# A change to a kernel

A Trainium2 kernel in raw Bass. Each change is traced through the code before it is run; then its result is given, and at the end why.

## The inputs

From the reference program:

~~~python
kernel_name = 'mk_seq_postln_d1_jaxref_r4_151869'
_drawn_inputs = setup_inputs
def setup_inputs(seed: int=0):
    np.random.seed(seed)
    _w = jnp.asarray
    def _L0_attn_setup():
        import jax, jax.numpy as jnp
        import numpy as np
        D = 512
        HQ = 16
        HKV = 4
        HEAD_DIM = D // HQ
        REP = HQ // HKV
        key = jax.random.key(seed)
        kx, kq, kk, kv, ko = jax.random.split(key, 5)
        B, S = (2, 512)
        scale = 1.0 / np.sqrt(D)
        return {'x': jax.random.normal(kx, (B, S, D), dtype=jnp.float32), 'Wq': jax.random.normal(kq, (D, HQ * HEAD_DIM), dtype=jnp.float32) * scale, 'Wk': jax.random.normal(kk, (D, HKV * HEAD_DIM), dtype=jnp.float32) * scale, 'Wv': jax.random.normal(kv, (D, HKV * HEAD_DIM), dtype=jnp.float32) * scale, 'Wo': jax.random.normal(ko, (D, D), dtype=jnp.float32) * scale}
    _L0_attn_in = _L0_attn_setup()
    def _L0_ffn_setup():
        import jax, jax.numpy as jnp
        import numpy as np
        QMAX = 127.0
        QMIN = -128.0
        key = jax.random.key(seed)
        k1, k2, k3 = jax.random.split(key, 3)
        B, N, D, O = (4, 1024, 512, 512)
        x = jax.random.normal(k1, (B, N, D), dtype=jnp.float32)
        weight = jax.random.normal(k2, (O, D), dtype=jnp.float32)
        bias = jax.random.normal(k3, (O,), dtype=jnp.float32)
        return {'x': x, 'weight': weight, 'bias': bias}
    _L0_ffn_in = _L0_ffn_setup()
    _d = {'L0_attn_x': _L0_attn_in['x'], 'L0_attn_Wq': _L0_attn_in['Wq'], 'L0_attn_Wk': _L0_attn_in['Wk'], 'L0_attn_Wv': _L0_attn_in['Wv'], 'L0_attn_Wo': _L0_attn_in['Wo'], 'L0_ffn_weight': _L0_ffn_in['weight'], 'L0_ffn_bias': _L0_ffn_in['bias']}
    _x0 = _d['L0_attn_x']
    _d['L0_attn_x'] = jax.random.normal(jax.random.fold_in(jax.random.key(seed), 1), (8, 512, 512), dtype=_x0.dtype)
    del _x0
    return _d
def setup_inputs(seed=0):
    import zlib
    import numpy as np
    out = dict(_drawn_inputs(seed))
    spreads = {}
    factors = {}
    for name, (base, spread) in spreads.items():
        noise = np.random.default_rng([zlib.crc32(name.encode()), seed]).standard_normal(out[name].shape)
        drawn = base * np.exp(spread * noise) if base else spread * noise
        out[name] = jnp.asarray(drawn.astype(out[name].dtype))
    for name, factor in factors.items():
        out[name] = (out[name] * factor).astype(out[name].dtype)
    return out
~~~

## The kernel

This version passes the check below. Parts that the changes do not touch are left out, as marked.

~~~python
from contextlib import ExitStack
import concourse.bass as bass
from concourse import mybir
F32 = mybir.dt.float32
F32R = mybir.dt.float32r
BF16 = mybir.dt.bfloat16
F16 = mybir.dt.float16
ALU = mybir.AluOpType
ACT = mybir.ActivationFunctionType
AX_X = mybir.AxisListType.X
P = 128
HEAD = 32
NKV = 4
# ... lines 14 to 16 left out
FREE = 1
ROUND = 12582912.0
HALF_BITS = 0x4200
HALF_AT, HALF_STEP = 3.0, 512.0
K, Q0, V, VT, Q1, Q2, Q3 = 4, 5, 6, 7, 8, 9, 10
FRONT = 11
SPLIT_AT = {0: 0, 1: 1, 2: 2, 3: 3, K: 4, Q0: 5, Q1: 6, Q2: 7, Q3: 8}
SPLITS = 9
Q_JOB = (Q0, Q1, Q2, Q3)
# ... lines 26 to 32 stand in the diff
    front_act={Q3: 3, 0: 6, 1: 10, 2: 12, 3: 14, K: 21, Q0: 26, V: 32, VT: 34, Q1: 37, Q2: 50},
    front_dve={Q3: 3, 0: 7, 1: 11, 2: 13, 3: 15, K: 22, Q0: 28, Q1: 39, Q2: 50},
    sums_pe=(7, 23, 37, 52),
    inv_act=(7, 24, 38, 53),
# ... lines 37 to 43 stand in the diff
    o_hi_act=(11, 16, 34, 45),
    o_lo_dve=(12, 21, 34, 46),
    wo_pe=((14, 16), (26, 27, 28), (39, 40), (49, 50)),
    load_sp=(14, 16, 36, 45),
    res1_dve=(16, 28, 40, 51),
    stats1_dve=(18, 29, 41, 52),
    rstd1_pool=(19, 30, 43, 54),
    norm1_act=(19, 31, 43, 54),
    maxx_dve=(21, 32, 43, 55),
    round_act=(21, 33, 45, 57),
    xq_pe=(23, 35, 46, 58),
    xq_act=(23, 35, 46, 58),
    add_bias_dve=(22, 35, 45, 57),
    ffn_pe=(24, 36, 47, 60),
    rescale_dve=(24, 36, 47, 60),
    res2_dve=(24, 36, 48, 61),
    stats2_dve=(25, 36, 48, 62),
    rstd2_pool=(26, 36, 52, 63),
    norm2_act=(29, 44, 52, 63))
FIRST = dict(
    front_pe={Q3: (0, 1, 2, 3), 0: (6,), 1: (10,), 2: (12,), 3: (16,), K: (18, 19, 20), Q0: (23, 25), V: (29, 31,
        32), VT: (34,), Q1: (37, 39, 40), Q2: (43, 44, 47, 48)},
    front_act={Q3: 3, 0: 7, 1: 10, 2: 12, 3: 15, K: 20, Q0: 26, V: 32, VT: 34, Q1: 39, Q2: 49},
    front_dve={Q3: 4, 0: 9, 1: 11, 2: 13, 3: 16, K: 21, Q0: 27, Q1: 41, Q2: 49},
    sums_pe=(14, 22, 35, 51),
    inv_act=(15, 22, 35, 50),
# ... lines 70 to 76 stand in the diff
LAST = dict(
    front_pe={Q3: (0, 1)},
    front_act={Q3: 2},
    front_dve={Q3: 4},
    sums_pe=(7, 22, 38, 55),
    inv_act=(7, 22, 39, 55),
# ... lines 83 to 89 stand in the diff
    o_hi_act=(10, 20, 32, 40),
    o_lo_dve=(12, 22, 36, 47),
    wo_pe=((13, 14, 16), (26, 27, 28), (39, 40), (50, 51, 52)),
    load_sp=(18, 24, 42, 50),
    res1_dve=(16, 28, 41, 52),
    stats1_dve=(17, 29, 41, 52),
    rstd1_pool=(18, 31, 42, 55),
    norm1_act=(20, 32, 43, 55),
    maxx_dve=(20, 32, 43, 57),
    round_act=(21, 33, 45, 57),
    xq_pe=(22, 35, 46, 59),
    xq_act=(22, 35, 46, 59),
    add_bias_dve=(22, 34, 47, 57),
    ffn_pe=(24, 36, 47, 61),
    rescale_dve=(24, 36, 48, 61),
    res2_dve=(25, 37, 49, 62),
    stats2_dve=(26, 37, 55, 62),
    rstd2_pool=(29, 42, 57, 62),
    norm2_act=(29, 43, 57, 63))
def plan_of(front, tail):
    return MIDDLE if front and tail else FIRST if front else LAST
WO_HI_ACT = (6, 8, 10, 13)
WO_LO_DVE = (9, 11, 12, 14)
PREPARE_DVE = 15
SPREAD_SCALES = 23
WEIGHT_T_PE = (26, 34, 42, 47)
LAST_HI_ACT = (37, 44, 60)
LAST_LO_DVE = (39, 47, 61)
# ... lines 118 to 122 left out
def attention_ffn_kernel(nc, x, wq, wk, wv, wo, w_ffn, bias_ffn, out):
    B, S, D = x.shape
    KC = D // P
    QT = S // P
    GROUPS = D // (NKV * HEAD)
    STEPS = GROUPS * QT
    UNITS = STEPS * NKV
# ... lines 130 to 134 left out
    PASSES = 3 * KC
    assert (D, S, GROUPS, QT, KC) == (512, 512, 4, 4, 4) and B % 2 == 0
    with ExitStack() as ctx:
        def sb(name, shape, dt=F32):
            return ctx.enter_context(nc.sbuf_tensor(name, shape, dt))
        def bank(name, n=1):
            return ctx.enter_context(nc.psum_tensor(name, [P, n, 512], F32))
        def sem(name):
            return ctx.enter_context(nc.semaphore(name))
        ident = sb("ident", [P, P])
        ident_half = sb("ident_half", [P, P], F16)
        ones = sb("ones", [P, P])
        wq_hi, wq_lo = (sb(f"wq_{h}", [P, KC, GROUPS, P], F32R) for h in ("hi", "lo"))
        wkv_hi, wkv_lo = (sb(f"wkv_{h}", [P, KC, 2, P], F32R) for h in ("hi", "lo"))
        wo_hi, wo_lo = (sb(f"wo_{h}", [P, GROUPS, D], F32R) for h in ("hi", "lo"))
        w_int = sb("w_int", [P, KC, D], BF16)
        w_scale = sb("w_scale", [P, D])
        bias = sb("bias", [P, D])
        x_tok = sb("x_tok", [P, QT, D])
        x_hi, x_lo = (sb(f"x_{h}", [P, KC, S], F32R) for h in ("hi", "lo"))
        q_parts = sb("q_parts", [P, 2, S])
        k_parts = sb("k_parts", [P, 2, S])
        q_stack = sb("q_stack", [P, GROUPS, NKV, S], F32R)
        k_stack = sb("k_stack", [P, 2, NKV, S], F32R)
        v_tok = sb("v_tok", [P, 2, QT, P])
        row_max = sb("row_max", [P, 2, NKV * QT])
        neg_max = sb("neg_max", [NKV * QT, 2, P])
# ... lines 162 to 168 stand in the diff
        mv1, mv2 = sb("mv1", [P, QT, 2]), sb("mv2", [P, QT, 2])
        rs1, rs2 = sb("rs1", [P, QT, 4]), sb("rs2", [P, QT, 4])
        small = sb("small", [P, 3])
        stack_mark = sb("stack_mark", [P, 3])
        freed_mark = sb("freed_mark", [P, 6])
        x_scale = sb("x_scale", [P, QT, 3])
        w_stat = x_scale[:].rearrange("p t n -> p (t n)").rearrange("p (n c) -> p n c", c=KC)
        s_bank, st_bank = bank("s_bank", 2), bank("st_bank", 2)
        o_bank, z_bank, front_bank, tail_bank = (bank(n)[:, 0, :] for n in ("o_bank", "z_bank", "front_bank", "tail_bank"))
        y_sb, xn_sb, z_sb, u_sb = (sb(n, [P, D]) for n in ("y_sb", "xn_sb", "z_sb", "u_sb"))
        xq_sb = sb("xq_sb", [P, KC, P], BF16)
        one_set = dict(y=y_sb[:], xn=xn_sb[:], z=z_sb[:], u=u_sb[:], xq=xq_sb[:], bank=tail_bank)
        last_sets = [dict(y=x_tok[:, t, :], xn=probs[:, 0, t, :], z=probs[:, 1, t, :], u=probs[:, 2, t, :],
                          xq=probs[:, 3, t, 0:D // 2].bitcast(BF16).rearrange("p (c t) -> p c t", c=KC),
                          bank=(front_bank, s_bank[:, 0, :], s_bank[:, 1, :], tail_bank)[t]) for t in range(QT)]
        first_bank = {0: front_bank, 1: tail_bank, 2: s_bank[:, 0, :], 3: s_bank[:, 1, :], K: st_bank[:, 0, :],
                      Q0: st_bank[:, 1, :], V: o_bank, VT: front_bank, Q1: tail_bank, Q2: o_bank}
        first_parts = {V: probs[:, 2, 0:1, :], Q1: probs[:, 2, 1:3, :], Q2: probs[:, 3, 0:2, :]}
        wq_raw, wkv_raw, wo_raw, wf_raw = probs[:, 0], probs[:, 1], o_norm[:, 0], o_norm[:, 1]
        consts_set, ident_set = sem("consts_set"), sem("ident_set")
        wq_in, wo_in, wf_in, bias_in = (sem(n) for n in ("wq_in", "wo_in", "wf_in", "bias_in"))
        wkv_in = (sem("wk_in"), sem("wv_in"))
        wkv_hi_done, wkv_lo_done, wq_hi_done, wq_lo_done = (sem(n) for n in ("wkv_hi_done", "wkv_lo_done", "wq_hi_done", "wq_lo_done"))
        wo_hi_done, wo_lo_done = sem("wo_hi_done"), sem("wo_lo_done")
        w_max_done, w_stat_done, w_diag_done, w_bcast = (sem(n) for n in ("w_max_done", "w_stat_done", "w_diag_done", "w_bcast"))
        w_rounded, w_clipped, w_t_done, w_t_read = (sem(n) for n in ("w_rounded", "w_clipped", "w_t_done", "w_t_read"))
        x_tok_in = [sem(f"x_tok_in{n}") for n in range(QT)]
        front_done, front_hi, front_lo = sem("front_done"), sem("front_hi"), sem("front_lo")
        q_stacked = [sem(f"q_stacked{i}") for i in range(GROUPS)]
        k_stacked = sem("k_stacked")
        first_k_stacked = [sem(f"first_k_stacked{j}") for j in range(NKV)]
        first_q_stacked = [sem(f"first_q_stacked{j}") for j in range(NKV)]
        first_q2_stacked = sem("first_q2_stacked")
# ... lines 202 to 208 stand in the diff
        last_hi_done, last_lo_done = sem("last_hi_done"), sem("last_lo_done")
        x_res_in, y_done, mv1_done, mv2_done = (sem(n) for n in ("x_res_in", "y_done", "mv1_done", "mv2_done"))
        rs1_done, rs2_done = sem("rs1_done"), sem("rs2_done")
        xn_done, xmax_done, xsc_done, xinv_done = sem("xn_done"), sem("xmax_done"), sem("xsc_done"), sem("xinv_done")
        xb_done, round_done, xqt_done, xqt_read = sem("xb_done"), sem("round_done"), sem("xqt_done"), sem("xqt_read")
        ffn_done, u_done, z2_done = (sem(n) for n in ("ffn_done", "u_done", "z2_done"))
        out_done, out_stored = sem("out_done"), sem("out_stored")
        def wait(eng, s, value):
            if not (isinstance(value, int) and value <= 0):
                eng.wait_ge(s, value)
        def leads_of(b, p, u):
            if isinstance(b, int) and b == 0 and u < LEAD - FIRST_LEAD:
                places = (FIRST_LEAD + 2 * u, FIRST_LEAD + 2 * u + 1)
            elif is_last(b) and u + LEAD >= UNITS:
# ... lines 223 to 225 left out
            for place in places:
                over, n = divmod(place, UNITS)
                yield b + over, (p + over) % 2, n // (QT * NKV), n // QT % NKV, n % QT
        def before(b, p, i):
            return (b, p, i - 1) if i else (b - 1, 1 - p, GROUPS - 1)
        def buffers(b, t):
            return last_sets[t] if isinstance(b, int) and b == B - 1 else one_set
        def is_last(b):
            return isinstance(b, int) and b == B - 1
        def stack_heads(eng, heads, dst, parts, done):
            for j in heads:
                for r, part in enumerate(parts):
                    eng.dma_start(dst[r * HEAD:(r + 1) * HEAD, j, :].bitcast(F32),
                                  part[j * HEAD:(j + 1) * HEAD, :]).then_inc(done, 16)
        def first_stack_k(eng, j):
            eng.wait_ge(front_lo, SPLIT_AT[K] + 1)
            hi, lo = k_parts[:, 0, :], k_parts[:, 1, :]
            stack_heads(eng, (j,), k_stack[:, 0, :, :], (hi, lo, hi), first_k_stacked[j])
        def first_stack_q(eng, j):
            eng.wait_ge(front_lo, SPLIT_AT[Q0] + 1)
# ... lines 246 to 249 left out
        def _(pe):
# ... lines 251 to 276 left out
            def front_in_turn(b, f, part, parts):
                if part == 0:
                    if f in (VT, Q1):
                        wait(pe, front_hi, b * FRONT + f)
                    else:
                        wait(pe, front_lo, b * SPLITS + (SPLIT_AT[Q0] + 1 if f == V else SPLIT_AT[f]))
                    if isinstance(b, int) and b == 0:
                        pe.wait_ge(wq_lo_done, GROUPS)
                front_job(b, f, front_bank, k_parts, share(part, parts) if f >= K and f != VT else range(PASSES))
            def scores(b, p, i, j, qt):
                if qt == 0 and isinstance(b, int) and b == 0 and i == 0:
# ... lines 288 to 293 left out
                wait(pe, max_done, b * UNITS + (i * NKV + j) * QT + qt - 1)
                nc.tensor.matmul(s_bank[:, qt % 2, :], q_stack[0:STACK, i, j, qt * P:(qt + 1) * P],
                                 k_stack[0:STACK, p, j, :], start=True, stop=True).then_inc(s_done, 1)
            def scores_t(b, p, u):
# ... lines 298 to 300 left out
                wait(pe, exp_done, b * UNITS + u - 1)
                nc.tensor.matmul(st_bank[:, j % 2, :], k_stack[0:STACK_M, p, j, kt * P:(kt + 1) * P],
                                 q_stack[0:STACK_M, i, j, :], start=True, stop=True).then_inc(st_done, 1)
            def pv(b, p, s):
                i, kt = divmod(s, QT)
                if s == 0:
                    pe.wait_ge(front_hi, b * FRONT + VT + 1)
# ... lines 308 to 314 stand in the diff
                    last = nc.tensor.matmul(o_bank[rows, :], v_tok[:, p, kt, rows], probs[:, kt, j, :],
                                            start=(kt == 0), stop=(kt == QT - 1), skip_group_check=True)
                last.then_inc(pv_done, 1)
# ... lines 318 to 323 stand in the diff
                    for j in range(NKV):
                        last = nc.tensor.matmul(z_bank[j * HEAD:(j + 1) * HEAD, :], ones[:, 0:HEAD], addend[:, j, :],
# ... lines 326 to 339 stand in the diff
                    last.then_inc(wo_done, 1)
            def last_out_proj(t, first, end):
                if first == 0:
                    if t == 0:
                        pe.wait_ge(front_lo, B * SPLITS)
# ... lines 345 to 351 stand in the diff
                last = passes(last_sets[t]["bank"], part_of(x_hi), part_of(x_lo), lambda g: wo_hi[:, g, :],
                              lambda g: wo_lo[:, g, :], range(3 * first, 3 * end))
                if end == GROUPS:
                    last.then_inc(wo_done, 1)
            def xq_transpose(b, t):
# ... lines 357 to 359 left out
                for c in range(KC):
                    last = nc.tensor.transpose(w["bank"].bitcast(F16)[:, c * P:(c + 1) * P], low[:, c * P:(c + 1) * P],
                                               ident_half[:])
                last.then_inc(xqt_done, 1)
            def ffn(b, t):
                w = buffers(b, t)
                pe.wait_ge(xqt_read, b * QT + t + 1)
                for c in range(KC):
                    last = nc.tensor.matmul(w["bank"], w["xq"][:, c, :], w_int[:, c, :], start=(c == 0), stop=(c == KC - 1))
                last.then_inc(ffn_done, 1)
            def spread_scales():
                pe.wait_ge(ident_set, 3)
                pe.wait_ge(w_diag_done, KC)
                for o in range(KC):
# ... lines 374 to 376 left out
            def weight_transpose(c):
                if c == 0:
                    pe.wait_ge(w_clipped, KC)
                pe.wait_ge(w_t_read, c + 1)
                for o in range(KC):
                    last = nc.tensor.transpose(tail_bank[:, o * P:(o + 1) * P], wf_raw[:, o, c * P:(c + 1) * P], ident[:])
                last.then_inc(w_t_done, 1)
            def segment(b, p, front, tail):
                plan = plan_of(front, tail)
                for u in range(UNITS):
                    s, j = divmod(u, NKV)
# ... lines 388 to 397 stand in the diff
                            gb, _, gi = before(b, p, i)
                            sums(gb, gi)
                    if u in plan["max_pe"]:
                        i = plan["max_pe"].index(u) + 1
                        if i < GROUPS or front:
                            max_t(b + i // GROUPS, i % GROUPS)
                    for f, units in plan["front_pe"].items():
                        if u in units and (front or f == Q3):
                            front_in_turn(b if f == Q3 else b + 1, f, units.index(u), len(units))
                    for t in range(QT):
                        if tail and u == plan["xq_pe"][t]:
                            xq_transpose(b - 1, t)
                        if tail and u == plan["ffn_pe"][t]:
                            ffn(b - 1, t)
                        if tail and u in plan["wo_pe"][t]:
                            out_proj(b - 1, t, plan["wo_pe"][t].index(u), len(plan["wo_pe"][t]))
# ... lines 414 to 420 left out
            for f in range(K):
                front_job(0, f, first_bank[f], None)
            pe.wait_ge(front_lo, K)
            pe.wait_ge(wkv_lo_done, 1)
            front_job(0, K, first_bank[K], None)
            pe.wait_ge(wq_lo_done, 1)
            front_job(0, Q0, first_bank[Q0], None)
            pe.wait_ge(wkv_lo_done, 2)
            front_job(0, V, first_bank[V], None)
            pe.wait_ge(front_hi, V + 1)
            front_job(0, VT, first_bank[VT], first_parts[V])
            pe.wait_ge(wq_lo_done, 2)
            front_job(0, Q1, first_bank[Q1], None)
            pe.wait_ge(wq_lo_done, 3)
            for n in range(FIRST_LEAD):
                scores(0, 0, 0, n // QT, n % QT)
                if n in FIRST_Q2_AFTER:
                    front_job(0, Q2, first_bank[Q2], None, share(FIRST_Q2_AFTER.index(n), len(FIRST_Q2_AFTER)))
            max_t(0, 0)
            segment(0, 0, front=True, tail=False)
            with pe.Fori(1, B - 2, 2) as b:
# ... lines 442 to 448 stand in the diff
            last_out_proj(QT - 1, 0, 3)
            for t in range(QT):
                last_out_proj(t, 3, 4)
            for step, t in LAST_TAIL:
                if step == "xqt":
# ... lines 454 to 457 left out
        def _(act):
            def front_part(b, p, f, source, parts):
                act.wait_ge(front_done, b * FRONT + f + 1)
                if f < K:
                    last = nc.scalar.copy(x_hi[:, :, f * P:(f + 1) * P], source.rearrange("p (c t) -> p c t", c=KC))
                elif f == V:
                    last = nc.scalar.copy(parts[:, 0, :], source)
                elif f == VT:
# ... lines 466 to 469 left out
            def front_in_turn(b, p, f):
                if f in Q_JOB:
                    n = Q_JOB.index(f)
                    wait(act, q_stacked[n - 1], (b + (n > 0)) * STACKED)
                if f == K:
                    wait(act, k_stacked, b * STACKED)
                if f == V:
                    act.wait_ge(k_stacked, (b + 1) * STACKED)
                front_part(b, p, f, front_bank, k_parts if f in (K, V) else q_parts)
            def first_front(f):
                front_part(0, 0, f, first_bank[f], first_parts.get(f, k_parts if f == K else q_parts))
# ... lines 481 to 487 left out
            def last_split_hi(i):
                act.wait_ge(norm_done, (B - 1) * GROUPS + i + 1)
                act.wait_ge(front_done, B * FRONT)
                nc.scalar.copy(x_hi[:, i, :], o_norm[:, 1, i, :]).then_inc(last_hi_done, 1)
            def exp(b, u):
                i, kt, j = u // (QT * NKV), u // NKV % QT, u % NKV
                if j == 0:
                    wait(act, pv_done, b * STEPS + u // NKV - 3)
                    wait(act, sum_done, (b * GROUPS + i - 1) * ADDS + (NKV, NKV, 2 * NKV, 3 * NKV)[kt])
                    if isinstance(b, int) and b == 0 and i == 0:
                        act.wait_ge(*((wq_lo_done, GROUPS), (wkv_lo_done, 2), (q_stacked[1], STACKED),
# ... lines 499 to 511 stand in the diff
                nc.scalar.activation(inv_sum[:], z_bank, ACT.Ln).then_inc(ln_done, 1)
                act.wait_ge(ln_done, b * GROUPS + i + 1)
                nc.scalar.activation(inv_sum[:], inv_sum[:], ACT.Exp, scale=-1.0).then_inc(inv_done, 1)
            def max_hi(b, i):
                wait(act, m_stacked[i - 1], (b + (i > 0)) * 32)
                act.wait_ge(mt_done, b * GROUPS + i + 1)
                nc.scalar.mul(neg_max[:, 0, :].bitcast(F32R), z_bank[0:NKV * QT, 0:P], -1.0).then_inc(mh_done, 1)
            def o_split_hi(b, p, t):
                act.wait_ge(norm_done, (b + 1) * GROUPS)
                act.wait_ge(wo_done, FREE + b * QT + t)
                nc.scalar.copy(o_hi[:], o_norm[:, p, :, t * P:(t + 1) * P]).then_inc(o_hi_done, 1)
            def normalize1(b, t):
                w = buffers(b, t)
                act.wait_ge(rs1_done, b * QT + t + 1)
                if not is_last(b):
                    act.wait_ge(xb_done, FREE + b * QT + t)
                nc.scalar.activation(w["xn"], w["y"], ACT.Identity, bias=rs1[:, t, 2:3], scale=rs1[:, t, 1:2]).then_inc(xn_done, 1)
            def round_x(b, t):
                w = buffers(b, t)
                act.wait_ge(xinv_done, b * QT + t + 1)
                nc.scalar.activation(w["y"], w["xn"], ACT.Copy, bias=ROUND + HALF_BITS,
                                     scale=x_scale[:, t, 2:3]).then_inc(round_done, 1)
            def xq_evacuate(b, t):
                w = buffers(b, t)
                act.wait_ge(xqt_done, FREE + b * QT + t + 1)
                nc.scalar.activation(w["xq"], w["bank"].bitcast(F16)[:, 0:D].rearrange("p (c t) -> p c t", c=KC), ACT.Copy,
                                     bias=-HALF_AT * HALF_STEP, scale=HALF_STEP).then_inc(xqt_read, 1)
# ... lines 539 to 553 stand in the diff
                            gb, _, gi = before(b, p, i)
                            inverse(gb, gi)
                    if u in plan["max_hi_act"]:
                        i = plan["max_hi_act"].index(u) + 1
                        if i < GROUPS or front:
                            max_hi(b + i // GROUPS, i % GROUPS)
                    for f, unit in plan["front_act"].items():
                        if u == unit and (front or f == Q3):
                            front_in_turn(b if f == Q3 else b + 1, p if f == Q3 else 1 - p, f)
                    for t in range(QT):
                        if tail and u == plan["o_hi_act"][t]:
                            o_split_hi(b - 1, 1 - p, t)
                        if tail and u == plan["norm1_act"][t]:
                            normalize1(b - 1, t)
                        if tail and u == plan["round_act"][t]:
                            round_x(b - 1, t)
                        if tail and u == plan["xq_act"][t]:
                            xq_evacuate(b - 1, t)
                        if tail and u == plan["norm2_act"][t]:
                            normalize2(b - 1, t)
                        if not tail and u == WEIGHT_T_PE[t] + 1:
                            act.wait_ge(w_t_done, t + 1)
# ... lines 576 to 591 left out
            first_front(K)
            wkv_part(1)
            first_front(Q0)
            wq_part(1)
            first_front(V)
            first_front(VT)
            wq_part(2)
            wq_part(3)
            first_front(Q1)
            first_front(Q2)
            max_hi(0, 0)
            segment(0, 0, front=True, tail=False)
            with act.Fori(1, B - 2, 2) as b:
# ... lines 605 to 611 stand in the diff
                if step == "norm1":
                    normalize1(B - 1, t)
                if step == "round":
                    round_x(B - 1, t)
                if step == "xq":
                    xq_evacuate(B - 1, t)
# ... lines 618 to 620 left out
        def _(dve):
            def front_part(b, f, source, parts):
                dve.wait_ge(front_hi, b * FRONT + f + 1)
                if f < K:
                    t = slice(f * P, (f + 1) * P)
                    last = nc.vector.tensor_tensor(x_lo[:, :, t], source.rearrange("p (c t) -> p c t", c=KC),
                                                   x_hi[:, :, t].bitcast(F32), ALU.subtract)
                else:
                    last = nc.vector.tensor_tensor(parts[:, 1, :].bitcast(F32R), source, parts[:, 0, :], ALU.subtract)
                last.then_inc(front_lo, 1)
            def first_front(f):
                front_part(0, f, first_bank[f], first_parts.get(f, k_parts if f == K else q_parts))
            def wkv_part(n):
                dve.wait_ge(wkv_hi_done, n + 1)
                nc.vector.tensor_tensor(wkv_lo[:, :, n, :], wkv_raw[:, :, n * P:(n + 1) * P],
                                        wkv_hi[:, :, n, :].bitcast(F32), ALU.subtract).then_inc(wkv_lo_done, 1)
            def wq_part(i):
                dve.wait_ge(wq_hi_done, i + 1)
                nc.vector.tensor_tensor(wq_lo[:, :, i, :].rearrange("p c (j d) -> p c j d", j=NKV),
                                        wq_raw.rearrange("p c (j i d) -> p i c j d", j=NKV, i=GROUPS)[:, i],
                                        wq_hi[:, :, i, :].bitcast(F32).rearrange("p c (j d) -> p c j d", j=NKV),
                                        ALU.subtract).then_inc(wq_lo_done, 1)
            def last_split_lo(i):
                dve.wait_ge(last_hi_done, i + 1)
                nc.vector.tensor_tensor(x_lo[:, i, :], o_norm[:, 1, i, :], x_hi[:, i, :].bitcast(F32),
                                        ALU.subtract).then_inc(last_lo_done, 1)
            def row_maxima(b, p, i, j, qt):
                if j == 0 and qt == 0:
                    wait(dve, mt_done, b * GROUPS + i - 1)
                dve.wait_ge(s_done, b * UNITS + (i * NKV + j) * QT + qt + 1)
                nc.vector.tensor_reduce(row_max[:, i % 2, j * QT + qt:j * QT + qt + 1], s_bank[:, qt % 2, :],
                                        AX_X, ALU.max).then_inc(max_done, 1)
            def max_lo(b, i):
                dve.wait_ge(mh_done, b * GROUPS + i + 1)
                nc.vector.scalar_tensor_tensor(out=neg_max[:, 1, :].bitcast(F32R), in0=z_bank[0:NKV * QT, 0:P],
                                               scalar=-1.0, in1=neg_max[:, 0, :], op0=ALU.mult,
                                               op1=ALU.subtract).then_inc(ml_done, 1)
# ... lines 658 to 673 stand in the diff
                                        ALU.subtract).then_inc(o_lo_done, 1)
            def residual1(b, t):
                w, n = buffers(b, t), b * QT + t
                if is_last(b):
                    dve.wait_ge(x_tok_in[t], B * 16 + 16)
                else:
                    dve.wait_ge(x_res_in, n * 16 + 16)
                dve.wait_ge(wo_done, FREE + n + 1)
                nc.vector.tensor_tensor(w["y"], w["bank"], w["y"], ALU.add).then_inc(y_done, 1)
# ... lines 683 to 689 left out
            def scale_of_x(b, t):
                n = b * QT + t
                dve.wait_ge(xn_done, n + 1)
                nc.vector.tensor_reduce(x_scale[:, t, 0:1], buffers(b, t)["xn"], AX_X, ALU.max,
                                        apply_absolute_value=True).then_inc(xmax_done, 1)
                dve.wait_ge(xmax_done, n + 1)
                nc.vector.tensor_scalar(x_scale[:, t, 1:2], x_scale[:, t, 0:1], 1.0 / QMAX, 1e-12, ALU.mult,
                                        ALU.max).then_inc(xsc_done, 1)
                dve.wait_ge(xsc_done, n + 1)
                nc.vector.reciprocal(x_scale[:, t, 2:3], x_scale[:, t, 1:2]).then_inc(xinv_done, 1)
            def add_bias(b, t):
                w, n = buffers(b, t), b * QT + t
                dve.wait_ge(xn_done, n + 1)
                if not is_last(b):
                    dve.wait_ge(out_done, FREE + n)
                nc.vector.tensor_tensor(w["z"], w["xn"], bias[:], ALU.add).then_inc(xb_done, 1)
# ... lines 706 to 722 stand in the diff
                    if n == 0:
                        dve.wait_ge(wf_in, 16)
                        dve.wait_ge(bias_in, 16)
                    nc.vector.tensor_reduce(w_stat[:, 0, n:n + 1], wf_raw[:, n, :], AX_X, ALU.max,
                                            apply_absolute_value=True).then_inc(w_max_done, 1)
                elif n == KC:
                    dve.wait_ge(w_max_done, KC)
                    nc.vector.tensor_scalar(w_stat[:, 1, :], w_stat[:, 0, :], 1e-8, 1.0 / QMAX, ALU.max,
                                            ALU.mult).then_inc(w_stat_done, 1)
                    dve.wait_ge(w_stat_done, 1)
                    nc.vector.reciprocal(w_stat[:, 2, :], w_stat[:, 1, :]).then_inc(w_stat_done, 1)
                elif n == KC + 1:
                    dve.wait_ge(w_stat_done, 2)
                    for o in range(KC):
                        nc.vector.tensor_scalar(xn_sb[:, o * P:(o + 1) * P], ident[:], w_stat[:, 1, o:o + 1], None,
                                                ALU.mult).then_inc(w_diag_done, 1)
                elif n < 2 * KC + 2:
                    o = n - KC - 2
                    nc.vector.tensor_scalar(wf_raw[:, o, :], wf_raw[:, o, :], w_stat[:, 2, o:o + 1], ROUND, ALU.mult,
                                            ALU.add).then_inc(w_rounded, 1)
# ... lines 743 to 745 left out
            def segment(b, p, front, tail):
                plan = plan_of(front, tail)
                for u in range(UNITS):
# ... lines 749 to 762 left out
                    for f, unit in plan["front_dve"].items():
                        if u == unit and (front or f == Q3):
                            front_part(b if f == Q3 else b + 1, f, front_bank, k_parts if f == K else q_parts)
                    for t in range(QT):
                        if tail and u == plan["o_lo_dve"][t]:
                            o_split_lo(b - 1, 1 - p, t)
                        if tail and u == plan["res1_dve"][t]:
                            residual1(b - 1, t)
                        if tail and u == plan["stats1_dve"][t]:
                            statistics1(b - 1, t)
                        if tail and u == plan["maxx_dve"][t]:
                            scale_of_x(b - 1, t)
                        if tail and u == plan["add_bias_dve"][t]:
                            add_bias(b - 1, t)
                        if tail and u == plan["rescale_dve"][t]:
                            rescale(b - 1, t)
                        if tail and u == plan["res2_dve"][t]:
                            residual2(b - 1, t)
                        if tail and u == plan["stats2_dve"][t]:
                            statistics2(b - 1, t)
                        if not tail and u == WO_LO_DVE[t]:
                            dve.wait_ge(wo_hi_done, t + 1)
                            nc.vector.tensor_tensor(wo_lo[:, t, :], wo_raw[:, t, :], wo_hi[:, t, :].bitcast(F32),
                                                    ALU.subtract).then_inc(wo_lo_done, 1)
                        if not front and t < QT - 1 and u == LAST_LO_DVE[t]:
                            last_split_lo(t)
                    if not tail and u >= PREPARE_DVE:
                        prepare_ffn_weight(u - PREPARE_DVE)
            for n, value in enumerate((-0.5, LN_EPS, -1.0)):
# ... lines 792 to 798 stand in the diff
            first_front(1)
            wkv_part(0)
            first_front(2)
            first_front(3)
            wq_part(0)
            first_front(K)
            wkv_part(1)
            first_front(Q0)
# ... lines 807 to 809 left out
            first_front(Q1)
            for n in range(FIRST_LEAD):
                row_maxima(0, 0, 0, n // QT, n % QT)
                if n == FIRST_Q2_AFTER[-1] + 1:
                    first_front(Q2)
# ... lines 815 to 836 left out
        def _(pool):
            def add_probs(b, s, j):
                i, kt = divmod(s, QT)
                if kt == 1:
                    wait(pool, z_done, b * GROUPS + i)
                    first = probs[:, 0, j, :]
                else:
                    pool.wait_ge(sum_done, (b * GROUPS + i) * ADDS + (kt - 2) * NKV + j + 1)
                    first = prob_sum[:, j, :]
                pool.wait_ge(exp_done, b * UNITS + s * NKV + j + 1)
                nc.gpsimd.tensor_tensor(prob_sum[:, j, :], first, probs[:, kt, j, :], ALU.add).then_inc(sum_done, 1)
            def inv_std(n, t, mv, mv_done, rs, done):
# ... lines 849 to 854 left out
                nc.gpsimd.tensor_tensor(rs[:, t, 2:3], rs[:, t, 3:4], rs[:, t, 1:2], ALU.mult).then_inc(done, 1)
# ... lines 856 to 880 left out
            pool.wait_ge(front_lo, SPLIT_AT[Q2] + 1)
# ... lines 882 to 898 left out
            for step, t in LAST_TAIL:
# ... lines 900 to 902 left out
                if step == "bias":
                    w = last_sets[t]
                    pool.wait_ge(xn_done, n + 1)
                    nc.gpsimd.tensor_tensor(w["z"], w["xn"], bias[:], ALU.add).then_inc(xb_done, 1)
# ... lines 907 to 909 left out
        def _(sp):
            def load_x(b, t):
                wait(sp, front_done, (b - 1) * FRONT + t + 1)
# ... lines 913 to 925 left out
            def load_residual(b, t):
                sp.wait_ge(xqt_done, FREE + b * QT + t)
                sp.dma_start(y_sb[:], x[b, t * P:(t + 1) * P, :]).then_inc(x_res_in, 16)
            def store(b, t):
                sp.wait_ge(out_done, FREE + b * QT + t + 1)
                sp.dma_start(out[b, t * P:(t + 1) * P, :], buffers(b, t)["u"]).then_inc(out_stored, 16)
# ... lines 932 to 975 left out
            sp.wait_ge(out_stored, FREE + 16 * B * QT)
# ... lines 977 to 993 left out
~~~

## The check

Each version is built for the chip and then run in the instruction-level simulator with its race detector on. The run must end, and the outputs must be finite and agree with the reference within bounds. A version can fail by a data race, a semaphore race, a deadlock, NaN or inf, wrong values, a read of memory that it has not written, or a refusal by the build. The simulator fills memory that was never written with NaN and refuses most reads of bytes that still belong to an earlier tile.

## Change 1, to the kernel above

~~~diff
--- before.py
+++ after.py
@@ -26,7 +26,7 @@
 LEAD = 24
 FIRST_LEAD = 16
 FIRST_Q2_AFTER = (1, 5, 7, 9)
-PV_AT = 1
+PV_STEPS, PV_LAG = 1, 11
 MIDDLE = dict(
     front_pe={Q3: (0, 1, 3), 0: (5,), 1: (9,), 2: (13,), 3: (15,), K: (18, 20, 21), Q0: (24, 25, 26), V: (29, 31,
         32), VT: (34,), Q1: (36, 38), Q2: (43, 44, 47)},
@@ -37,7 +37,6 @@
     correct_dve=(9, 25, 40, 54),
     scale_dve=(9, 26, 43, 55),
     norm_dve=(11, 33, 44, 59),
-    o_act=(3, 17, 36, 52),
     max_pe=(10, 27, 42, 55),
     max_hi_act=(10, 27, 42, 56),
     max_lo_dve=(10, 27, 42, 59),
@@ -70,7 +69,6 @@
     correct_dve=(19, 23, 37, 53),
     scale_dve=(21, 26, 44, 56),
     norm_dve=(22, 32, 46, 59),
-    o_act=(1, 17, 34, 49),
     max_pe=(9, 25, 40, 56),
     max_hi_act=(9, 25, 39, 56),
     max_lo_dve=(10, 27, 39, 57))
@@ -83,7 +81,6 @@
     correct_dve=(9, 23, 42, 56),
     scale_dve=(9, 27, 42, 60),
     norm_dve=(9, 31, 42, 60),
-    o_act=(3, 18, 36, 49),
     max_pe=(10, 25, 44, 60),
     max_hi_act=(10, 27, 44, 54),
     max_lo_dve=(10, 27, 44, 51),
@@ -162,7 +159,6 @@
         probs = sb("probs", [P, QT, NKV, S])
         prob_sum = sb("prob_sum", [P, NKV, S])
         inv_sum = sb("inv_sum", [P, S])
-        one_ish = sb("one_ish", [P, S])
         o_norm = sb("o_norm", [P, 2, GROUPS, S])
         o_hi, o_lo = (sb(f"o_{h}", [P, GROUPS, P], F32R) for h in ("hi", "lo"))
         stats = sb("stats", [P, QT, 6])
@@ -202,7 +198,7 @@
         s_done, max_done = sem("s_done"), sem("max_done")
         mt_done, mh_done, ml_done = sem("mt_done"), sem("mh_done"), sem("ml_done")
         m_stacked = [sem(f"m_stacked{i}") for i in range(GROUPS)]
-        st_done, exp_done, pv_done, o_read = sem("st_done"), sem("exp_done"), sem("pv_done"), sem("o_read")
+        st_done, exp_done, pv_done = sem("st_done"), sem("exp_done"), sem("pv_done")
         sum_done, z_done, ln_done, inv_done = sem("sum_done"), sem("z_done"), sem("ln_done"), sem("inv_done")
         correct_done, scaled_done, norm_done = sem("correct_done"), sem("scaled_done"), sem("norm_done")
         o_hi_done, o_lo_done, wo_done = sem("o_hi_done"), sem("o_lo_done"), sem("wo_done")
@@ -308,7 +304,7 @@
                     if isinstance(b, int) and b == 0:
                         pe.wait_ge(front_lo, SPLIT_AT[Q2] + 1)
                 if kt == 0:
-                    wait(pe, o_read, b * GROUPS + i)
+                    wait(pe, scaled_done, b * GROUPS + i)
                 pe.wait_ge(exp_done, b * UNITS + (s + 1) * NKV)
                 for j in range(NKV):
                     rows = slice(j * HEAD, (j + 1) * HEAD)
@@ -318,6 +314,8 @@
             def sums(b, i):
                 pe.wait_ge(ml_done, b * GROUPS + i + 2 if not (is_last(b) and i == GROUPS - 1) else B * GROUPS)
                 apart = is_last(b) and i == GROUPS - 1
+                if apart:
+                    pe.wait_ge(norm_done, B * GROUPS - 1)
                 pe.wait_ge(sum_done, (b * GROUPS + i) * ADDS + ADDS - (2 * NKV if apart else 0))
                 addends = (prob_sum[:], probs[:, QT - 2], probs[:, QT - 1]) if apart else (prob_sum[:],)
                 for n, addend in enumerate(addends):
@@ -326,14 +324,14 @@
                                                 start=(n == 0), stop=(n == len(addends) - 1), skip_group_check=True)
                 last.then_inc(z_done, 1)
             def max_t(b, i):
-                wait(pe, correct_done, b * GROUPS + i - 1)
+                wait(pe, norm_done, b * GROUPS + i - 1)
                 pe.wait_ge(max_done, b * UNITS + (i + 1) * QT * NKV)
                 nc.tensor.transpose(z_bank[0:NKV * QT, 0:P], row_max[:, i % 2, :], ident[:]).then_inc(mt_done, 1)
             def out_proj(b, t, part, parts):
                 if part == 0:
                     pe.wait_ge(o_hi_done, b * QT + t + 1)
                     pe.wait_ge(o_lo_done, b * QT + t + 1)
-                    pe.wait_ge(u_done, FREE + b * QT + t)
+                    pe.wait_ge(z2_done, FREE + b * QT + t)
                 last = passes(tail_bank, lambda g: o_hi[:, g, :], lambda g: o_lo[:, g, :], lambda g: wo_hi[:, g, :],
                               lambda g: wo_lo[:, g, :], share(part, parts))
                 if part == parts - 1:
@@ -345,7 +343,7 @@
                     elif t < QT - 1:
                         pe.wait_ge(max_done, B * UNITS)
                     else:
-                        pe.wait_ge(u_done, FREE + (B - 1) * QT)
+                        pe.wait_ge(z2_done, FREE + (B - 1) * QT)
                 pe.wait_ge(last_hi_done, end)
                 pe.wait_ge(last_lo_done, end)
                 part_of = lambda m: (lambda g: m[:, g, t * P:(t + 1) * P])
@@ -388,10 +386,12 @@
                     scores_t(b, p, u)
                     for lead in leads_of(b, p, u):
                         scores(*lead)
-                    if j == PV_AT and s > 0:
-                        pv(b, p, s - 1)
-                    if j == PV_AT and s == 0 and tail:
-                        pv(b - 1, 1 - p, STEPS - 1)
+                    for first in range(0, STEPS, PV_STEPS):
+                        for n in range(first, first + PV_STEPS):
+                            if u == first * NKV + PV_LAG:
+                                pv(b, p, n)
+                            if u + UNITS == first * NKV + PV_LAG and tail:
+                                pv(b - 1, 1 - p, n)
                     if u in plan["sums_pe"]:
                         i = plan["sums_pe"].index(u)
                         if i or tail:
@@ -442,7 +442,10 @@
                 segment(b, 1, front=True, tail=True)
                 segment(b + 1, 0, front=True, tail=True)
             segment(B - 1, 1, front=False, tail=True)
-            pv(B - 1, 1, STEPS - 1)
+            for first in range(0, STEPS, PV_STEPS):
+                for n in range(first, first + PV_STEPS):
+                    if first * NKV + PV_LAG >= UNITS:
+                        pv(B - 1, 1, n)
             sums(B - 1, GROUPS - 1)
             for t in range(QT - 1):
                 last_out_proj(t, 2, 3)
@@ -499,13 +502,6 @@
                                       (q_stacked[2], STACKED))[kt])
                 act.wait_ge(st_done, b * UNITS + u + 1)
                 nc.scalar.activation(probs[:, kt, j, :], st_bank[:, j % 2, :], ACT.Exp, scale=SCALE).then_inc(exp_done, 1)
-            def o_evacuate(b, p, i):
-                act.wait_ge(pv_done, b * STEPS + (i + 1) * QT)
-                if isinstance(b, int) and b == 0 and i == 0:
-                    act.wait_ge(wo_lo_done, GROUPS)
-                if isinstance(b, int) and b == 1 and i == 0:
-                    act.wait_ge(w_t_done, KC)
-                nc.scalar.mul(o_norm[:, p, i, :], o_bank, -1.0).then_inc(o_read, 1)
             def inverse(b, i):
                 wait(act, norm_done, b * GROUPS + i)
                 act.wait_ge(z_done, b * GROUPS + i + 1)
@@ -539,15 +535,13 @@
             def normalize2(b, t):
                 w = buffers(b, t)
                 act.wait_ge(rs2_done, b * QT + t + 1)
+                if not is_last(b):
+                    act.wait_ge(out_stored, FREE + (b * QT + t) * 16)
                 nc.scalar.activation(w["u"], w["z"], ACT.Identity, bias=rs2[:, t, 2:3], scale=rs2[:, t, 1:2]).then_inc(out_done, 1)
             def segment(b, p, front, tail):
                 plan = plan_of(front, tail)
                 for u in range(UNITS):
                     exp(b, u)
-                    if u in plan["o_act"]:
-                        i = plan["o_act"].index(u)
-                        if i or tail:
-                            o_evacuate(*before(b, p, i))
                     if u in plan["inv_act"]:
                         i = plan["inv_act"].index(u)
                         if i or tail:
@@ -605,7 +599,6 @@
                 segment(b, 1, front=True, tail=True)
                 segment(b + 1, 0, front=True, tail=True)
             segment(B - 1, 1, front=False, tail=True)
-            o_evacuate(B - 1, 1, GROUPS - 1)
             inverse(B - 1, GROUPS - 1)
             last_split_hi(GROUPS - 1)
             for step, t in LAST_TAIL:
@@ -658,16 +651,21 @@
             def correct(b, i):
                 dve.wait_ge(inv_done, b * GROUPS + i + 1)
                 wait(dve, norm_done, b * GROUPS + i)
-                nc.vector.tensor_tensor(one_ish[:], z_bank, inv_sum[:], ALU.mult).then_inc(correct_done, 1)
+                nc.vector.scalar_tensor_tensor(out=z_bank, in0=z_bank, scalar=-1.0, in1=inv_sum[:], op0=ALU.mult,
+                                               op1=ALU.mult).then_inc(correct_done, 1)
             def scale_o(b, p, i):
-                dve.wait_ge(o_read, b * GROUPS + i + 1)
+                dve.wait_ge(pv_done, b * STEPS + (i + 1) * QT)
                 dve.wait_ge(inv_done, b * GROUPS + i + 1)
-                nc.vector.tensor_tensor(o_norm[:, p, i, :], o_norm[:, p, i, :], inv_sum[:], ALU.mult).then_inc(scaled_done, 1)
+                if isinstance(b, int) and b == 0 and i == 0:
+                    dve.wait_ge(wo_lo_done, GROUPS)
+                if isinstance(b, int) and b == 1 and i == 0:
+                    dve.wait_ge(w_t_done, KC)
+                nc.vector.tensor_tensor(o_norm[:, p, i, :], o_bank, inv_sum[:], ALU.mult).then_inc(scaled_done, 1)
             def normalize(b, p, i):
                 dve.wait_ge(scaled_done, b * GROUPS + i + 1)
                 dve.wait_ge(correct_done, b * GROUPS + i + 1)
-                nc.vector.scalar_tensor_tensor(out=o_norm[:, p, i, :], in0=one_ish[:], scalar=2.0, in1=o_norm[:, p, i, :],
-                                               op0=ALU.subtract, op1=ALU.mult).then_inc(norm_done, 1)
+                nc.vector.scalar_tensor_tensor(out=o_norm[:, p, i, :], in0=z_bank, scalar=2.0, in1=o_norm[:, p, i, :],
+                                               op0=ALU.add, op1=ALU.mult).then_inc(norm_done, 1)
             def o_split_lo(b, p, t):
                 dve.wait_ge(o_hi_done, b * QT + t + 1)
                 nc.vector.tensor_tensor(o_lo[:], o_norm[:, p, :, t * P:(t + 1) * P], o_hi[:].bitcast(F32),
@@ -706,17 +704,15 @@
             def rescale(b, t):
                 w, n = buffers(b, t), b * QT + t
                 dve.wait_ge(ffn_done, n + 1)
-                if not is_last(b):
-                    dve.wait_ge(out_stored, FREE + n * 16)
-                nc.vector.scalar_tensor_tensor(out=w["u"], in0=w["bank"], scalar=x_scale[:, t, 1:2],
+                nc.vector.scalar_tensor_tensor(out=w["bank"], in0=w["bank"], scalar=x_scale[:, t, 1:2],
                                                in1=w_scale[:], op0=ALU.mult, op1=ALU.mult).then_inc(u_done, 1)
             def residual2(b, t):
                 w, n = buffers(b, t), b * QT + t
-                dve.wait_ge(u_done, FREE + n + 1)
+                dve.wait_ge(u_done, n + 1)
                 dve.wait_ge(xb_done, FREE + n + 1)
-                nc.vector.tensor_tensor(w["z"], w["u"], w["z"], ALU.add).then_inc(z2_done, 1)
+                nc.vector.tensor_tensor(w["z"], w["bank"], w["z"], ALU.add).then_inc(z2_done, 1)
             def statistics2(b, t):
-                dve.wait_ge(z2_done, b * QT + t + 1)
+                dve.wait_ge(z2_done, FREE + b * QT + t + 1)
                 statistics(t, buffers(b, t)["z"], mv2, mv2_done)
             def prepare_ffn_weight(n):
                 if n < KC:
@@ -792,7 +788,7 @@
                 last = nc.vector.memset(small[:, n:n + 1], value)
             last.then_inc(consts_set, 1)
             nc.vector.memset(ones[:], 1.0).then_inc(consts_set, 1)
-            for n, freed in enumerate((u_done, wo_done, xb_done, out_done, out_stored, xqt_done)):
+            for n, freed in enumerate((z2_done, wo_done, xb_done, out_done, out_stored, xqt_done)):
                 nc.vector.memset(freed_mark[:, n:n + 1], 0.0).then_inc(freed, FREE)
             nc.vector.memset(k_stack[STACK:P, :, :, :].bitcast(F32), 1.0).then_inc(consts_set, 1)
             first_front(0)
~~~

### Trace

1. The diff, hunk by hunk.
- Constants: `PV_AT = 1` becomes `PV_STEPS, PV_LAG = 1, 11`.
- Plans: the three `o_act` rows go. `correct_dve`, `scale_dve`, `norm_dve`, `max_pe`, `max_hi_act` and `max_lo_dve` keep their numbers.
- SBUF: `one_ish` goes. Semaphore `o_read` goes.
- `pv`: group start waits on `scaled_done` instead of `o_read`, guarding `o_bank`.
- `sums`: the last group gains a wait for `norm_done`.
- `max_t`: waits `norm_done` instead of `correct_done`, guarding `z_bank`.
- `out_proj`, `last_out_proj`: `u_done` becomes `z2_done`, guarding `tail_bank`.
- PE segment and epilogue: `pv(n)` is placed at unit 4n + 11, with the overflow in the next segment or at the end.
- ACT: `o_evacuate` and its calls go; `normalize2` gains the `out_stored` wait.
- DVE: `correct` writes `z_bank` in place, `scale_o` reads `o_bank` and `normalize` reads `z_bank`. `rescale` writes the bank, `residual2` reads it, and the FREE offset moves from `u_done` to `z2_done`.

2. PV placement. `u == first * NKV + PV_LAG` puts n=0 at u=11, n=3 at 23, n=4 at 27 and n=13 at 63. n=14 gives 67, so u=3 of the next segment, and n=15 gives u=7 there. The epilogue runs n with 4n+11 >= 64, so 14 and 15. Each step is issued once. Does ACT outrun or starve? `exp` at u=4s waits `pv_done` for s-3, meaning step s-4, which is issued at PE unit 4s-5. For s=4 that is pv(0) at u=11, before 16. For pv(12) of the last batch, PE is at 59. No cycle comes from this.

3. `v_tok` with late PV. Steps 14 and 15 of batch b-1 read half 1-p at u=3 and 7. VT for b+1 is issued at PE unit 34, and ACT copies it only after `front_done`. Matmuls complete in program order by the Trainium skill's TensorE page, so those reads are over.

4. `o_bank`. `scale_o` waits `pv_done` (b*16 + 4(i+1)) and reads the bank, and the next group's `pv` waits `scaled_done` b*4+i. In the first segment, is pv(4) at PE unit 27 reachable? `scale_dve` index 1 is at DVE unit 26 and needs pv(3), PE unit 23, plus inverse index 1 at ACT unit 22. Taken alone this chain is ordered. The two waits that left with `o_evacuate`, `wo_lo_done` and `w_t_done`, reappear in `scale_o`, the new first writer of `o_norm`.

5. Operands. `correct` has PSUM in0 and SBUF `inv_sum` as in1, with fp32 PSUM out. `normalize` has `z_bank` and `o_norm`. `residual2` has the bank and `w["z"]`. None has two PSUM tensor inputs, and all PSUM writes are fp32. The algebra is -z*inv + 2, times o*inv, which equals the old double-negated product.

6. `z_bank`. It holds both the sums and the transposed maxima. The old `max_t` could overwrite it once `one_ish` was made; now it must stay until `normalize`. The new wait is `wait(pe, norm_done, b * GROUPS + i - 1)`. Can that value be reached before PE has to move on? The indices come first. On PE and ACT, plan index i with `before(b, p, i)` means group i-1, and index 0 runs only with a tail. The maxima use `index(u) + 1`, so index 1 is group 2.

7. The DVE dispatch lines for these jobs are left out. Does index 1 of `norm_dve` also mean group 0? The numbers settle it. In FIRST, `inv_act` index 1 is at 22 for group 0. If `correct` index 0 (unit 19) served group 0, DVE would stop there awaiting `inv_done`, while PE, needing `sums` at 22, would be stopped by `scores` waiting for row maxima, since it can lead by only two score tiles. The old kernel would have hung, so index 1 serves group 0: `correct` 23, `scale_o` 26, `normalize` 32.

8. First segment, b=0, tail absent, walked by unit.
- PE u=9: max_t(0,1) waits `norm_done` >= 0, which is skipped. ACT `max_hi` is at 9 and DVE `max_lo` at 10. These pass.
- PE u=22: sums(0,0) waits `ml_done` >= 2 (groups 0 and 1, both done) and `sum_done` for twelve adds, the last needing exp of u=15. It passes.
- ACT u=22: inverse(0,0) passes. DVE u=23: correct(0,0) gives `correct_done` = 1.
- PE u=25: `max_pe` index 1, so max_t(0,2). It now waits `norm_done` >= 0 + 2 - 1 = 1. Before the change it waited `correct_done` >= 1, met at DVE unit 23.
- `norm_done` = 1 comes only from normalize(0,0), at DVE unit 32.

9. Can DVE get to 32 while PE stands at 25? At unit 27 it meets `max_lo_dve` index 1, max_lo(0,2), with `dve.wait_ge(mh_done, b * GROUPS + i + 1)`, value 3. The third `mh_done` is from max_hi(0,2) at ACT unit 25, which waits `mt_done` >= 3. The third `mt_done` is on the transpose inside max_t(0,2), the instruction PE is holding back. So PE awaits DVE unit 32, DVE unit 27 awaits ACT, and ACT awaits PE. DVE also needs `s_done` from scores that PE issues after unit 25, a second closing of the same loop.

10. Does any other engine increment `norm_done`? Only `normalize` has `.then_inc(norm_done, 1)`, and the `freed_mark` loop does not list it. The cycle holds on every timing. MIDDLE has it too: max_t(b,1) at PE unit 10 needs `norm_done` >= 4b, while group 3 is normalized at DVE unit 11, behind `max_lo` at 10.

11. Remaining places. `z2_done` takes the FREE offset, and `residual2` and `statistics2` shift accordingly: `u_done` n+1, `z2_done` FREE+n+1. `out_proj` waits z2_done FREE + n, after residual2 of tile n-1 has read the bank. `normalize2` now owns the write of `u` and waits for the previous store. In `sums`, `norm_done` B*4-1 protects the final `z_bank`. Nothing here fails earlier than unit 25 of batch 0.

12. Weighing. `z_bank` and `o_bank` look well guarded, so a race is unlikely to appear first. The stronger `max_t` wait is paired with plan numbers that place `normalize` after `max_lo` on DVE, and this closes a cycle in batch 0, certain on every schedule. The forecast is a hang.

Verdict before the run: it deadlocks (chance of passing: 3 in 100).

### Result

The version deadlocked.

~~~text
DeadlockException: Deadlock detected!
simulate(): machine quiescent with 9 timeline(s) still parked — deadlock:
  Core 0: DVE waits for PE, PE waits for DVE.
  The program has branches, so an instruction said to be still to come may never run.
  Core 0: DVE is stuck at I-4827 (TensorReduce, kernel.py:644): s_done (Sem143) is 50 and must be >= 51. PE I-419 (Matmult, kernel.py:291) would add 1, but comes 9 instructions after I-408, where PE is stuck; 205 more instructions would add to it.
  Core 0: PE is stuck at I-408 (EventSemaphore, just before kernel.py:329): norm_done (Sem161) is 0 and must be >= 1. DVE I-4850 (TensorScalarPtr, kernel.py:667) would add 1, but comes 12 instructions after I-4827, where DVE is stuck; 15 more instructions would add to it.
  Core 0: SP is stuck at I-7598 (DMACopy, kernel.py:921): ml_done (Sem147) is 2 and must be >= 3. DVE I-4835 (TensorScalarPtr, kernel.py:648) would add 1, but comes 4 instructions after I-4827, where DVE is stuck; 13 more instructions would add to it.
  Core 0: ACT is stuck at I-3123 (Activation, kernel.py:514): mt_done (Sem145) is 2 and must be >= 3. PE I-409 (Matmult, kernel.py:329) would add 1, but comes 1 instruction after I-408, where PE is stuck; 13 more instructions would add to it.
  Core 0: PL is stuck at I-6403 (TensorTensor, kernel.py:843): exp_done (Sem153) is 26 and must b
~~~

## Trying a fix

Step 9 names the cycle: PE's I-408 needs `norm_done` 1, but DVE is stuck at I-4827, needing `s_done` 51, before `normalize`. The plans must normalize before each later `max_t`; MIDDLE, FIRST and LAST need it, and FIRST's third `scale_o` must precede PE unit 43.

~~~diff
--- before.py
+++ after.py
@@ -36,7 +36,7 @@
     inv_act=(7, 24, 38, 53),
     correct_dve=(9, 25, 40, 54),
-    scale_dve=(9, 26, 43, 55),
-    norm_dve=(11, 33, 44, 59),
-    max_pe=(10, 27, 42, 55),
+    scale_dve=(9, 26, 40, 55),
+    norm_dve=(9, 26, 41, 55),
+    max_pe=(10, 27, 42, 56),
     max_hi_act=(10, 27, 42, 56),
     max_lo_dve=(10, 27, 42, 59),
@@ -68,9 +68,9 @@
     inv_act=(15, 22, 35, 50),
     correct_dve=(19, 23, 37, 53),
-    scale_dve=(21, 26, 44, 56),
-    norm_dve=(22, 32, 46, 59),
+    scale_dve=(21, 24, 39, 55),
+    norm_dve=(22, 24, 39, 55),
     max_pe=(9, 25, 40, 56),
-    max_hi_act=(9, 25, 39, 56),
-    max_lo_dve=(10, 27, 39, 57))
+    max_hi_act=(9, 25, 40, 56),
+    max_lo_dve=(10, 27, 41, 57))
 LAST = dict(
     front_pe={Q3: (0, 1)},
@@ -80,6 +80,6 @@
     inv_act=(7, 22, 39, 55),
     correct_dve=(9, 23, 42, 56),
-    scale_dve=(9, 27, 42, 60),
-    norm_dve=(9, 31, 42, 60),
+    scale_dve=(9, 24, 42, 57),
+    norm_dve=(9, 24, 42, 57),
     max_pe=(10, 25, 44, 60),
     max_hi_act=(10, 27, 44, 54),
~~~

Each `normalize` now stands in a DVE unit before the dependent `max_t`, and no earlier than the PE unit of its last `pv`: 7, 23, 39 or 55. `scale_o` also precedes the next group's `pv` at 11, 27, 43 or 59, and each `max_lo` still precedes the group that uses it. Every wait stays. The remaining risk is the left-out DVE and SP dispatch order, or a race that the deadlock hid. Chance of passing: 82 in 100.

The patched version passed the check.

The patched version passed the check and was not run on a chip. It moves plan units so that each `normalize` that a `max_t` waits for can run first, and it adds and removes no wait, so it cures the fault. The FIRST `scale_dve` move (44 to 39) was not tested alone, but the `normalize` of that group, moved to 39, waits for that `scale_o` in any case. The order of the jobs inside a DVE unit rests on left-out lines.

## Why change 1 failed

The deciding rule comes from the code and the message: each engine's stream is in order, so a wait closes a cycle when its increment stands behind an instruction that needs work which the waiting engine issues only after that wait. Before the change `max_t` waited for `correct_done`, planned at DVE unit 23, ahead of PE unit 25, and `one_ish` kept the product outside the bank. The debugging page of the Trainium skill names unsatisfiable waits as a cause of hangs, so a chip would hang too (not run).

The trace in hindsight. The forecast was right, and steps 8 to 10 decided it. One point in step 9 is false: "At unit 27 it meets `max_lo_dve` index 1". DVE does not get there; it parks on a score that is PE unit 26 work, so the step's "second closing" is the loop reported. Step 7 inferred left-out DVE dispatch lines from plan numbers, and the message agrees. The MIDDLE cycle of step 10 was not reached in the failing run, but its numbers recount correctly. Step 4 compared `scale_dve` with `pv` for group 0 only; for group 1 FIRST had 44 against `pv(8)` at unit 43.

To carry over. When a buffer's release moves to a later job in a hand-placed schedule, compare the unit of that job with the unit of each wait on it in every plan, and check that nothing ahead of the job on its own engine needs work that stands behind that wait.
